# A change to a kernel

A Trainium2 kernel in raw Bass. Each change is traced through the code before it is run; then its result is given, and at the end why.

## The inputs

The reference program's inputs, by name, type and shape:

~~~text
x: float32 [8, 256, 256]
ctx_1024: float32 [8, 256, 256]
mask_BxSxS2_ik0: int32 [8, 256, 256]
L0_xattn_Wq: float32 [256, 256]
L0_xattn_Wk: float32 [256, 256]
L0_xattn_Wv: float32 [256, 256]
L0_xattn_bv: float32 [256]
L0_xattn_Wo: float32 [256, 256]
L0_xattn_bo: float32 [256]
L0_ffn_weight: float32 [256, 256]
L1_xattn_Wq: float32 [256, 256]
L1_xattn_bq: float32 [256]
L1_xattn_Wk: float32 [256, 256]
L1_xattn_bk: float32 [256]
L1_xattn_Wv: float32 [256, 256]
L1_xattn_bv: float32 [256]
L1_xattn_Wo: float32 [256, 256]
L1_xattn_bo: float32 [256]
L1_ffn_gate_w: float32 [16, 256]
L1_ffn_w_gate: float32 [16, 256, 128]
L1_ffn_w_up: float32 [16, 256, 128]
L1_ffn_w_down: float32 [16, 128, 256]
L1_ffn_ws_gate: float32 [256, 256]
L1_ffn_ws_up: float32 [256, 256]
L1_ffn_ws_down: float32 [256, 256]
L2_xattn_Wq: float32 [256, 256]
L2_xattn_bq: float32 [256]
L2_xattn_Wk: float32 [256, 256]
L2_xattn_bk: float32 [256]
L2_xattn_Wv: float32 [256, 256]
L2_xattn_bv: float32 [256]
L2_xattn_qn_scale: float32 [256]
L2_xattn_qn_bias: float32 [256]
L2_xattn_kn_scale: float32 [256]
L2_xattn_kn_bias: float32 [256]
L2_xattn_vn_scale: float32 [256]
L2_xattn_vn_bias: float32 [256]
L2_xattn_Wo: float32 [256, 256]
L2_xattn_bo: float32 [256]
L2_ffn_w_gate: float32 [1024, 256]
L2_ffn_w_up: float32 [1024, 256]
L2_ffn_w_down: float32 [256, 1024]
L3_ffn_qweights: int32 [6, 256, 256]
L3_ffn_scales: float32 [6, 256, 16]
L3_ffn_biases: float32 [6, 256]
L3_ffn_lora_a: float32 [6, 32, 256]
L3_ffn_lora_b: float32 [6, 256, 32]
L3_ffn_ln_gamma: float32 [3, 256]
L3_ffn_ln_beta: float32 [3, 256]
~~~

## The kernel

This version passes the check below. Parts that the changes do not touch are left out, as marked.

~~~python
from contextlib import ExitStack
import concourse.bass as bass
from concourse import mybir
F32 = mybir.dt.float32
BF16 = mybir.dt.bfloat16
I32 = mybir.dt.int32
ALU = mybir.AluOpType
ACT = mybir.ActivationFunctionType
AX = mybir.AxisListType
P = 128
B, S, D = 8, 256, 256
KT = D // P
H, DH = 16, 16
SJ = S // P
NT = B * SJ
E, TOP_K, INNER_E = 16, 2, 128
# ... lines 17 to 19 left out
GROUPS = 2
NB = B // GROUPS
GT = TOP_K * NB * S // P + E - 1
NTILE = GROUPS * GT
# ... lines 24 to 27 left out
HG = 4
HPG = H // HG
# ... lines 30 to 32 left out
NSPLIT = len(SPLIT_Q)
KROWS = NSPLIT * DH
KALL = KROWS + 2 * HPG
NEG = -1e30
SCALE = DH ** -0.5
ROUND = 1.5 * 2.0 ** 23
LN_EPS = 1e-5
L2_EPS = 1e-6
CLIP = 1e-5
Q_MAX = 127.0
W_L0Q, W_L0K, W_L0V, W_L0F, W_L1Q, W_L1K, W_L1V = range(7)
W_L2Q, W_L2K, W_L2V = range(3)
W_QKV = ((W_L0Q, W_L0K, W_L0V), (W_L1Q, W_L1K, W_L1V))
N_VEC1, N_VEC2, N_VEC = 4, 6, 12
V_BV, V_BO = (0, 2), (1, 3, 5)
V_L2BQ, V_L2BK, V_L2BV, V_L2VS, V_L2VB = range(5)
V_L3B = 6
C_L1BQ, C_L1BK, C_QS, C_QB, C_KS, C_KB, C_G, C_BETA = 0, 1, 2, 3, 4, 5, 6, 9
N_COL = 12
CAUSAL = (True, True, False, False)
def interleave(first, second, lead=3):
    order = [(first, b) for b in range(lead)]
    for b in range(lead, B):
        order += [(second, b - lead), (first, b)]
    return order + [(second, b) for b in range(B - lead, B)]
FIRST = ((0, 0), (0, 1), (0, 2), (1, 0), (0, 3), (1, 1), (1, 2), (1, 3),
         (0, 4), (0, 5), (0, 6), (1, 4), (0, 7), (1, 5), (1, 6), (1, 7))
# ... lines 60 to 72 stand in the diff
    n = SLOT[L, b] - 2
    return ORDER[n] if n >= 0 else None
class Signal:
    def __init__(self, sem, known, unit=1):
        self.sem, self.known, self.unit, self.order = sem, known, unit, {}
    def step(self, key):
        self.order.setdefault(key, len(self.order))
        return self.sem, self.unit
    def at(self, key):
        return self.sem, self.unit * (self.known.get(key, 0) + 1)
def time_of(L):
# ... lines 84 to 147 stand in the diff
    part.load(0, b)
# ... lines 149 to 216 stand in the diff
        yield 8.0 + 8.0 * n
        part.fill(n)
    for g in range(GROUPS):
        yield TILE_AT[g] - 6.0
        part.tile_experts(g)
        yield TILE_AT[g] - 4.5
        part.assign(g)
def tile(part, i):
    g, n = divmod(i, GT)
    t = TILE_AT[g] + n * TILE_STEP[g]
    yield t
# ... lines 228 to 246 stand in the diff
    t = MERGE_AT[g] + n * MERGE_STEP[g]
    yield t
    part.fetch(b)
    yield t + 6.0
# ... lines 251 to 259 stand in the diff
        part.raw_load(c)
        yield 98.0 + 12.0 * c
        part.raw_sum(c)
# ... lines 263 to 269 stand in the diff
        part.raw_round(c)
    yield LOW_AT
    part.low_load()
    for n in range(2 * NBLK):
        yield LOW_AT + 1.0 + 7.0 * n
        part.lora_load(n)
# ... lines 276 to 289 stand in the diff
    part.masks(b)
# ... lines 291 to 408 stand in the diff
    lanes += [tile(part, i) for i in range(NTILE)]
    lanes += [merge(part, b) for b in range(B)]
    for b in range(B):
        lanes += [f(part, b) for f in (before_first, between_first, after_first, shared_experts, loads_second,
                                       masks_second, query_second, keys_second, between_second, after_second, values_load)]
    for item in ORDER:
        lanes += [f(part, *item, hg) for f in (max_rows, head_group) for hg in range(HG)]
    due = {n: (next(lane), n) for n, lane in enumerate(lanes)}
    while due:
        t, n = min(due.values())
        clock[0] = t
        later = next(lanes[n], None)
        if later is None:
            del due[n]
        else:
            due[n] = (max(t, later), n)
def build(nc, known, x_d, ctx_t_d, ctx_d, mask_d, mask_t_d, w_d, wo_d, vec_d, col_d, gate_d,
          expert_d, wq_gate_d, wq_up_d, wq_down_d, w3_d, scale3_d, la_d, lb_d, out_d):
    made = {}
    with ExitStack() as ctx:
        def sb(name, shape, dt=F32):
            return ctx.enter_context(nc.sbuf_tensor(name, shape, dt))
        def signal(name, unit=1):
            made[name] = Signal(ctx.enter_context(nc.semaphore(name)), known.get(name, {}), unit)
            return made[name]
        w = sb("w", [P, 7, KT, D])
        w2 = sb("w2", [P, 3, KT, D])
# ... lines 436 to 453 left out
        xn_t = sb("xn_t", [P, B, KT, S])
        q_st = sb("q_st", [P, 2, H // 2, 2, S], BF16)
        k_st = sb("k_st", [P, 2, H // 2, 2, S], BF16)
        qf = sb("qf", [P, 2, 2, S])
        parts = sb("parts", [P, 3, 2, 2, S], BF16)
        v = sb("v", [P, 2, SJ, H, DPAD])
        probs = sb("probs", [P, 2 * HPG, SJ * S])
# ... lines 461 to 463 left out
        tri = sb("tri", [P, HG, HPG, 3])
        neg_max = sb("neg_max", [P, HG, HPG, SJ])
        max_parts = sb("max_parts", [P, HG, SJ, 2 * HPG], BF16)
        own = sb("own", [P, HPG], BF16)
        sum_inv = sb("sum_inv", [P, 2, SJ, HPG])
# ... lines 469 to 483 left out
        before = sb("before", [P, P])
        seen = sb("seen", [P, 3 * E])
# ... lines 486 to 494 left out
        owner = sb("owner", [P, GROUPS, E])
# ... lines 496 to 499 left out
        tile_diag = sb("tile_diag", [P, GT])
# ... lines 501 to 505 left out
        x_rows = [nc.dram_tensor(f"x_rows{g}", (GT * P, D), F32).ap() for g in range(GROUPS)]
        y_rows = [nc.dram_tensor(f"y_rows{g}", (GT * P, D), F32).ap() for g in range(GROUPS)]
# ... lines 508 to 537 left out
        def x_tile(i):
            return x_tiles[i // GT][:, i % RING, :]
        def y_tile(i):
            return y_tiles[i // GT][:, i % RING, :]
        def y_in(b, n):
            return x_tiles[b // NB][:, n % RING, :]
        def tile_rows(t, i):
            return t[i // GT][i % GT * P:(i % GT + 1) * P, :]
        def out_bias(L):
            return vec1[:, V_BO[L], :] if L < 2 else vec[:, V_BO[L], :]
        def mine(b):
            return slice(b * SJ, (b + 1) * SJ)
        def y_set(b):
            return y_sets[1 if b == B - 2 else 0]
        def h_of(b):
            return ctx_n[:, b % 3, :, :]
        def h_t(b):
            return xn_t[:, b % 2, :, :]
        def turned_of(p, b):
            if p == "l3f":
                return h_t(b)
            return xn_t[:, 2 if p == "l2a" else b % 6, :, :]
        NORMED = {"l0a": 0, "l0f": 1, "l1a": 1, "l1f": 2, "l2a": 0, "l2f": 1, "l3a": 2}
        def normed_of(p, b):
            return h_of(b) if p == "l3f" else xn[:, NORMED[p], :, :]
        def kind_of(p):
            return {"k": 1, "v": 2}.get(p, 0)
        ps = ctx.enter_context(nc.psum_tensor("ps", [P, 8, 512], F32))
        filled = [signal(f"filled{b}") for b in range(8)]
        drained = [signal(f"drained{b}") for b in range(8)]
        banks = {"s": (0, 1), "m": (2, 3), "c": (4, 5, 6, 7)}
        bank_of, held_by, clock = {}, {}, [0.0]
        drain_at = known.get("drain_at", {})
        new_drain_at = {}
        def claim(pe, key, use="c"):
            bank = bank_of[key] = min(banks[use], key=lambda n: (drain_at.get(held_by.get(n), -1e9), n))
            if bank in held_by:
                pe.wait_ge(*drained[bank].at(held_by[bank]))
            held_by[bank] = key
            drained[bank].step(key)
            return ps[:, bank, :]
        def tile_of(key):
            return ps[:, bank_of[key], :]
        def tile_filled(key):
            return filled[bank_of[key]].step(key)
        def tile_drained(key):
            new_drain_at[key] = clock[0]
            return drained[bank_of[key]].sem, 1
        def wait_filled(eng, key):
            eng.wait_ge(*filled[bank_of[key]].at(key))
        def wait_drained(eng, key):
            eng.wait_ge(*drained[bank_of[key]].at(key))
        def wait_all_drained(eng, keys):
            for key in {bank_of[key]: key for key in keys}.values():
                wait_drained(eng, key)
        load = {n: signal("load_" + n, 16) for n in (
            "w0", "w1", "w2", "w3", "w4", "w5", "w6", "w2nd", "wo", "vec1", "vec2", "vec3", "col", "gate",
            "low0", "low1", "low2", "low3", "low4", "low5")}
        const_ready = signal("const_ready")
        abs_sum = signal("abs_sum")
        sum_all = signal("sum_all")
        prep = signal("prep")
        raw_in = signal("raw_in", 16)
        round_in = signal("round_in", 16)
        lora_in = signal("lora_in", 16)
        x_in = [signal(f"x_in{r}", 16) for r in range(4)]
# ... lines 604 to 609 left out
        allot = signal("allot")
# ... lines 611 to 642 left out
        route = signal("route")
# ... lines 644 to 664 left out
        class Idle:
            load = ctx_load = mask_load = masks = ln = apply = turn = turned = k_out = k_hi = k_rest = q_out = q_hi = lambda *_: None
            q_rest = v_out = v_take = project_in = projected = project_out = project_add = ffn0 = ffn0_add = lambda *_: None
            logits = route = weigh = up = shared_tanh = shared_mult = shared_down = shared_add = sign = raw_load = raw_sum = raw_scale = raw_round = lambda *_: None
# ... lines 669 to 671 left out
            h_turned = store = score = exp = maxima = reduce = turn_max = rows = values = copy_output = output = lambda *_: None
            normalise = count = seen = allot = rows_begin = rows_at = allotted = place = scatter = fill = tile_experts = assign = gather = tile_turn = tile_turned = lambda *_: None
            tile_up = tile_tanh = tile_mult = tile_down = tile_out = tile_store = fetch = merge = lambda *_: None
        @block.tensor
        def _(pe):
            mm = nc.tensor.matmul
            pe.wait_ge(*const_ready.at("last"))
            def feature_out(key, weight, act_t):
                t = claim(pe, key)
# ... lines 681 to 685 left out
            def token_out(key, weight, act_t):
                t = claim(pe, key)
# ... lines 688 to 692 left out
            def turn_tokens(key, tok):
                t = claim(pe, key)
# ... lines 695 to 701 left out
            def score_for_max(L, b, hg, h4):
                r, h = side(L, b), hg * HPG + h4
                key = ("m", L, b, hg, h4)
                t = claim(pe, key, "m")
# ... lines 706 to 716 left out
            def score_for_exp(L, b, hg, h4):
                r, h = side(L, b), hg * HPG + h4
# ... lines 719 to 723 left out
                t = claim(pe, key, "s")
# ... lines 725 to 735 left out
            class Part(Idle):
# ... lines 737 to 742 left out
                    token_out(("v", L, b), w[:, W_QKV[L][2], :, :], ctx_t[:, b % 4, :, :])
                def token(what, b):
                    if what == "k":
                        pe.wait_ge(*load["w2nd"].at(0))
                        pe.wait_ge(*ctx_in[b % 4].at((2, b)))
                    if what == "q":
                        wait_drained(pe, ("xt", "l2a", b))
                        token_out(("q", 2, b), w2[:, W_L2Q, :, :], turned_of("l2a", b))
                    else:
                        token_out((what, 2, b), w2[:, W_L2K if what == "k" else W_L2V, :, :], ctx_t[:, b % 4, :, :])
                def token_turn(what, b):
                    pe.wait_ge(*ln_done.at((what, b, SJ - 1)))
                    turn_tokens((what + "t", b), toks[what])
                def turn(p, b):
                    pe.wait_ge(*ln_done.at((p, b, SJ - 1)))
                    turn_tokens(("xt", p, b), normed_of(p, b))
                def q_out(L, b):
                    wait_drained(pe, ("xt", f"l{L}a", b))
                    pe.wait_ge(*load[f"w{W_QKV[L][0]}"].at(0))
                    feature_out(("q", L, b), w[:, W_QKV[L][0], :, :], turned_of(f"l{L}a", b))
                def maxima(L, b, h):
                    if h == 0:
                        pe.wait_ge(*stacked["k"][side(L, b)].at((L, b, NSPLIT - 1)))
                        pe.wait_ge(*stacked["q"][side(L, b)].at((L, b, NSPLIT - 1)))
                        if L == 2:
                            pe.wait_ge(*mask_ready.at((b, 1)))
# ... lines 769 to 775 stand in the diff
                    last.then_inc(*tile_filled(("t", L, b, hg)))
                def score(L, b, h):
                    score_for_exp(L, b, *divmod(h, HPG))
                def values(L, b, hg):
                    r = side(L, b)
                    if hg == 0 and L < 2:
                        wait_drained(pe, ("v", L, b))
                    elif hg == 0:
                        pe.wait_ge(*v_ready.at((L, b, SJ - 1)))
                    t = claim(pe, ("o", L, b, hg))
                    wait_all_drained(pe, [("s", L, b, hg, h4) for h4 in range(HPG)])
                    for j in range(SJ):
                        skip = P if j and CAUSAL[L] else 0
                        for h4 in range(HPG):
                            last = mm(t[h4 * DPAD:(h4 + 1) * DPAD, skip:S], v[:, r, j, hg * HPG + h4, :],
                                      probs[:, (hg % 2) * HPG + h4, j * S:(j + 1) * S - skip],
                                      start=j == 0, stop=j == SJ - 1, tile_position=(0, h4 * DPAD),
                                      skip_group_check=True)
                    last.then_inc(*pv_done.step((L, b, hg)))
                def output(L, b, hg):
                    wait_drained(pe, ("o", L, b, hg))
                    t = claim(pe, ("ot", L, b, hg))
                    for a in range(SJ):
                        last = nc.tensor.transpose(t[:, a * P:(a + 1) * P], o_raw[:, hg % 2, a * P:(a + 1) * P], ident[:, :])
                    last.then_inc(*tile_filled(("ot", L, b, hg)))
                def project_in(L, b):
# ... lines 802 to 811 left out
                def logits(b):
                    wait_drained(pe, ("xt", "l1f", b))
                    pe.wait_ge(*load["gate"].at(0))
                    t = claim(pe, ("logit", b))
                    act_t = turned_of("l1f", b)
                    for a in range(SJ):
                        for kt in range(KT):
                            last = mm(t[:, a * E:(a + 1) * E], act_t[:, kt, a * P:(a + 1) * P], gate_w[:, kt, :],
                                      start=kt == 0, stop=kt == KT - 1)
                    last.then_inc(*tile_filled(("logit", b)))
                def count(b):
                    pe.wait_ge(*route.at(("chosen", b)))
                    t = claim(pe, ("cnt", b))
                    c = [chosen[:, b % 2, a, :] for a in range(SJ)]
                    mm(t[:, 0:E], before[:, :], c[0], start=True, stop=True)
                    mm(t[:, E:2 * E], before[:, :], c[1], start=True, stop=False)
                    mm(t[:, E:2 * E], ones[:, :], c[0], start=False, stop=True)
                    mm(t[:, 2 * E:3 * E], ones[:, :], c[0], start=True, stop=False)
                    mm(t[:, 2 * E:3 * E], ones[:, :], c[1], start=False, stop=True).then_inc(*tile_filled(("cnt", b)))
                def up(e, b):
                    wait_drained(pe, ("xt", "l1f", b))
                    pe.wait_ge(*shared_in.at(ES - 1))
                    t = claim(pe, ("eu", e, b))
# ... lines 835 to 840 left out
                def shared_down(b):
                    for e in range(E, ES):
                        wait_drained(pe, ("eu", e, b))
                    t = claim(pe, ("ed", b))
# ... lines 845 to 849 left out
                def assign(g):
                    pe.wait_ge(*plan.at(("diag", g)))
                    t = claim(pe, ("tile_e", g))
                    mm(t[:, 0:GT], ones[:, :], tile_diag[:, :], start=True, stop=True).then_inc(*tile_filled(("tile_e", g)))
                def tile_turn(i):
                    pe.wait_ge(*x_tile_in[i % RING].at(i))
                    t = claim(pe, ("gt", i))
# ... lines 857 to 859 left out
                def tile_up(i):
                    wait_drained(pe, ("gt", i))
                    pe.wait_ge(*w_tile_in[i % RING].at(i))
                    t = claim(pe, ("gu", i))
# ... lines 864 to 869 left out
                def tile_down(i):
                    wait_drained(pe, ("gu", i))
                    t = claim(pe, ("gd", i))
                    mm(t[:, 0:D], tile_act[:, i % 2, :], expert[:, i % RING, 2 * D:3 * D], start=True, stop=True).then_inc(
                        *tile_filled(("gd", i)))
                def raw_scale():
                    pe.wait_ge(*abs_sum.at(5))
                    t = claim(pe, "sum_all")
                    mm(t[:, 0:6], ones[:, :], wsum[:, :], start=True, stop=True).then_inc(*tile_filled("sum_all"))
                def lora(n):
                    pe.wait_ge(*lora_in.at((n, 3)))
                    t = claim(pe, ("lora", n))
# ... lines 882 to 884 left out
                def quantised(b):
                    pe.wait_ge(*xq_ready.at((b, SJ - 1)))
                    t = claim(pe, ("xq", b)).bitcast(BF16)
# ... lines 888 to 892 left out
                def hidden(T, c):
# ... lines 894 to 897 left out
                    for name, weight in (("hg", wq_gate), ("hu", wq_up)):
                        t = claim(pe, (name, T, c))
# ... lines 900 to 903 left out
                def down_turn(T):
                    a = T % SJ
                    pe.wait_ge(*hid_ready.at(T))
                    t = claim(pe, ("ht", T)).bitcast(BF16)
# ... lines 908 to 910 left out
                def down(T):
                    a = T % SJ
                    t = claim(pe, ("hd", T))
# ... lines 914 to 934 left out
            program(Part, clock)
        @block.scalar
        def _(act):
# ... lines 938 to 942 left out
            def split_hi(what, L, b):
                order = split_order[what]
                if order:
                    act.wait_ge(*part_lo.at((what, *order[-1])))
                    act.wait_ge(*stacked[what][side(*order[-1])].at((*order[-1], NSPLIT - 1)))
                order.append((L, b))
# ... lines 949 to 982 left out
            class Part(Idle):
# ... lines 984 to 989 left out
                def turned(p, b):
                    if (p, b) == ("l3f", 0):
                        act.wait_ge(*merged.at((B - 1, SJ - 1, TOP_K - 1)))
                    drain(("xt", p, b), turned_of(p, b))
                def apply(p, b):
# ... lines 995 to 1000 left out
                    if p != "l3f":
                        order = normed_order[NORMED[p]]
                        if order and order[-1][0] == "l2f":
                            act.wait_ge(*xq_ready.at((order[-1][1], SJ - 1)))
                        elif order:
                            wait_filled(act, ("xt", *order[-1]))
                        if order and order[-1][0] == "l1f":
                            act.wait_ge(*scattered.at((order[-1][1], SJ - 1, TOP_K - 1)))
                        order.append((p, b))
                    normalise(p, b, x[:, mine(b), :], normed_of(p, b), heads_last=p == "l3a")
                def exp(L, b, h):
                    width = SJ * S - P if CAUSAL[L] else SJ * S
                    hg, h4 = divmod(h, HPG)
                    key = ("s", L, b, hg, h4)
                    wait_filled(act, key)
                    nc.scalar.activation(probs[:, (hg % 2) * HPG + h4, 0:width], tile_of(key)[:, 0:width],
# ... lines 1017 to 1021 left out
                def rows(L, b, hg):
# ... lines 1023 to 1025 left out
                    nc.scalar.activation(out, tile_of(key)[KROWS:KALL, 0:S].unsqueeze(1).to_broadcast([2 * HPG, HPG, S]),
                                         ACT.Copy).then_inc(*tile_drained(key))
                def own_rows(r):
                    act.wait_ge(*const_ready.at("own"))
                    for hg in range(HG):
                        done = nc.scalar.activation(k_st[KROWS:KALL, r, 2 * hg:2 * hg + 2, :, :].rearrange("r h m t -> r (h m) t"),
                                                    own[KROWS:KALL, :].unsqueeze(2).to_broadcast([2 * HPG, HPG, S]), ACT.Copy)
# ... lines 1033 to 1035 left out
                def route(b):
                    act.wait_ge(*route.at(("shift", b)))
                    nc.scalar.activation(logit[:, b % 2, :, :], logit[:, b % 2, :, :], ACT.Exp).then_inc(*route_exp.step(b))
# ... lines 1039 to 1055 left out
                def tile_out(i):
                    if i == GT:
                        wait_filled(act, ("ed", B - 1))
                    if i % GT >= RING:
# ... lines 1060 to 1066 left out
                def hidden_tanh(T, c):
                    b, a = divmod(T, SJ)
                    act.wait_ge(*quant.at(("half_gate", b)))
                    if (T, c) == (0, 0):
                        act.wait_ge(*merged.at((NB - 1, SJ - 1, TOP_K - 1)))
                        for i in range(GT - RING, GT):
# ... lines 1073 to 1076 left out
                    nc.scalar.activation(hid[a][:, c * 512:(c + 1) * 512], tile_of(("hg", T, c)), ACT.Tanh,
                                         scale=half_gate[:, T:T + 1]).then_inc(*hid_tanh.step((T, c)))
# ... lines 1079 to 1090 left out
            program(Part, clock)
        @block.vector
        def _(dve):
# ... lines 1094 to 1132 left out
            def wait_x(p, b):
# ... lines 1134 to 1137 left out
                elif p == "l1a":
# ... lines 1139 to 1145 left out
            class Part(Idle):
                def masks(b):
                    dve.wait_ge(*mask_in.at((b, 1)))
                    if b > 1:
                        wait_filled(dve, ("s", 2, b - 2, HG - 1, HPG - 1))
# ... lines 1151 to 1197 left out
                def reduce(L, b, h):
                    hg, h4 = divmod(h, HPG)
                    key = ("m", L, b, hg, h4)
                    wait_filled(dve, key)
                    if CAUSAL[L]:
                        V.tensor_reduce(tri[:, hg, h4, :], tile_of(key)[:, 0:3 * P].rearrange("p (j t) -> p j t", t=P),
                                        AX.X, ALU.max, negate=True).then_inc(*tile_drained(key))
                    else:
                        V.tensor_reduce(neg_max[:, hg, h4, :], tile_of(key).rearrange("p (j t) -> p j t", j=SJ),
                                        AX.X, ALU.max, negate=True).then_inc(*tile_drained(key))
                    if h4 < HPG - 1:
                        return
                    wait_drained(dve, key)
                    if CAUSAL[L]:
                        V.tensor_tensor(neg_max[:, hg, :, :], tri[:, hg, :, 0:SJ], tri[:, hg, :, 0:3:2], ALU.min).then_inc(
                            *max_least.step((L, b, hg)))
                        dve.wait_ge(*max_least.at((L, b, hg)))
                    full = neg_max[:, hg, :, :].rearrange("p h j -> p j h")
                    hi, lo = [max_parts[:, hg, :, n * HPG:(n + 1) * HPG] for n in range(2)]
                    V.tensor_copy(hi, full).then_inc(*max_hi.step((L, b, hg)))
                    dve.wait_ge(*max_hi.at((L, b, hg)))
                    V.tensor_tensor(lo, full, hi, ALU.subtract).then_inc(*max_made.step((L, b, hg)))
                def normalise(L, b, hg):
# ... lines 1221 to 1231 left out
                    out = o_tok[:, r, :, hg * HPG * DH:(hg + 1) * HPG * DH].rearrange("p a (h d) -> p a h d", d=DH)
                    V.tensor_tensor(out, t[:, :, :, 0:DH], inv.unsqueeze(3).to_broadcast([P, SJ, HPG, DH]), ALU.mult).then_inc(
# ... lines 1234 to 1242 left out
                def route(b):
                    r = b % 2
                    lg = logit[:, r, :, :]
                    wait_filled(dve, ("logit", b))
                    V.tensor_copy(lg, tile_of(("logit", b))[:, 0:SJ * E].rearrange("p (t e) -> p t e", e=E)).then_inc(
                        *tile_drained(("logit", b)))
                    wait_drained(dve, ("logit", b))
                    V.tensor_reduce(lneg[:, r, :], lg, AX.X, ALU.max).then_inc(*route.step(("max", b)))
                    dve.wait_ge(*route.at(("max", b)))
                    V.tensor_tensor(lg, lg, lneg[:, r, :].unsqueeze(2).to_broadcast([P, SJ, E]),
                                    ALU.subtract).then_inc(*route.step(("shift", b)))
                def weigh(b):
                    r = b % 2
                    lg, sc = logit[:, r, :, :], score[:, r, :, :]
                    dve.wait_ge(*route_exp.at(b))
                    V.tensor_reduce(lsum[:, r, :], lg, AX.X, ALU.add).then_inc(*route.step(("sum", b)))
                    dve.wait_ge(*route.at(("sum", b)))
                    V.reciprocal(lsum[:, r, :], lsum[:, r, :]).then_inc(*route.step(("inverse", b)))
                    dve.wait_ge(*route.at(("inverse", b)))
                    V.tensor_tensor(sc[:, :, 0:E], lg, lsum[:, r, :].unsqueeze(2).to_broadcast([P, SJ, E]),
                                    ALU.mult).then_inc(*route.step(("score", b)))
                    dve.wait_ge(*route.at(("score", b)))
                    for a in range(SJ):
                        V.max(top[:, r, a, :], sc[:, a, 0:E]).then_inc(*route.step(("top", b, a)))
                    dve.wait_ge(*route.at(("top", b, SJ - 1)))
                    V.tensor_copy(wanted[:, r, :, 0:TOP_K], top[:, r, :, 0:TOP_K]).then_inc(*route.step(("wanted", b)))
                    dve.wait_ge(*route.at(("wanted", b)))
                    for a in range(SJ):
                        V.match_replace(marked[:, r, a, :], wanted[:, r, a, :], sc[:, a, :], 2.0).then_inc(*route.step(("mark", b, a)))
                    dve.wait_ge(*route.at(("mark", b, SJ - 1)))
                    V.tensor_scalar(chosen[:, r, :, :], marked[:, r, :, 0:E], 1.5, None, ALU.is_ge).then_inc(*route.step(("chosen", b)))
                def seen(b):
                    if b:
                        dve.wait_ge(*allot.at(("count", b - 1)))
                        dve.wait_ge(*allot.at(("at", b - 1)))
                    wait_filled(dve, ("cnt", b))
                    V.tensor_copy(seen[:, :], tile_of(("cnt", b))[:, 0:3 * E]).then_inc(*tile_drained(("cnt", b)))
                def place(b):
                    r, mine_b = b % 2, mine(b)
                    rows, sc = spot[:, r, :, :], score[:, r, :, :]
                    dve.wait_ge(*allot.at(("spot", b)))
# ... lines 1284 to 1293 left out
                def tile_experts(g):
                    dve.wait_ge(*allot.at(("owner", (g + 1) * NB - 1)))
                    V.tensor_reduce(tile_e[:, :], owner[:, g, :], AX.X, ALU.add).then_inc(*plan.step(("expert", g)))
                    dve.wait_ge(*plan.at(("expert", g)))
                    V.tensor_scalar(tile_diag[:, :], ident[:, 0:GT], tile_e[:, 0:1], None, ALU.mult).then_inc(*plan.step(("diag", g)))
                def assign(g):
                    wait_filled(dve, ("tile_e", g))
                    V.tensor_scalar(w_row[:, g * GT:(g + 1) * GT], tile_of(("tile_e", g))[:, 0:GT], float(P), lane_no[:, 0:1],
# ... lines 1302 to 1394 left out
                    V.scalar_tensor_tensor(cs, cs, 1.0, tile_of(("hg", T, c)), ALU.add, ALU.mult).then_inc(*tile_drained(("hg", T, c)))
# ... lines 1396 to 1437 left out
            program(Part, clock)
        @block.gpsimd
        def _(pool):
# ... lines 1441 to 1447 left out
            for name, out, value in (("ident", ident[:, :], 0.0), ("ident_b", ident_b[:, :], 0.0), ("ds", diag_s[:, :, :], 0.0),
                                     ("dt", diag_t[:, :, :], 0.0), ("v", v[:, :, :, :, :], 0.0), ("ones", ones[:, :], 1.0), ("half", neg_half[:, :], -0.5),
# ... lines 1450 to 1472 left out
            G.tensor_tensor(own[KROWS:KALL, :], ident_b[KROWS:KALL, KROWS:KROWS + HPG], ident_b[KROWS:KALL, KROWS + HPG:KALL],
# ... lines 1474 to 1487 left out
            class Part(Idle):
# ... lines 1489 to 1492 left out
                def turned(p, b):
                    if p in ("l0a", "l1a", "l2a"):
# ... lines 1495 to 1500 left out
                def allot(b):
                    def done(inst, key):
                        inst.then_inc(*allot.step((key, b)))
                        pool.wait_ge(*allot.at((key, b)))
                    old, new = (b + 1) % 2, b % 2
                    wait_drained(pool, ("cnt", b))
                    if b and b % NB == 0:
                        for key, out in (("cnt0", cnt[:, old, :]), ("nblk0", nblk[:, old, :]), ("move0", move[:, 0, :]), ("free0", free[:, :])):
                            done(G.memset(out, 0.0), key)
                    done(G.tensor_tensor(cnt[:, new, :], cnt[:, old, :], seen[:, 2 * E:3 * E], ALU.add), "count")
                    done(G.tensor_scalar(nblk[:, new, :], cnt[:, new, :], (P - 1) / 2.0, 1.0 / P, ALU.add, ALU.mult), "share")
                    done(G.tensor_scalar(nblk[:, new, :], nblk[:, new, :], ROUND, None, ALU.add), "round")
                    done(G.tensor_scalar(nblk[:, new, :], nblk[:, new, :], ROUND, None, ALU.subtract), "blocks")
                    done(G.tensor_tensor(blocks[:, 0, 8:8 + E], nblk[:, new, :], nblk[:, old, :], ALU.subtract), "more")
                    for n in range(4):
                        d = 1 << n
                        done(G.tensor_tensor(blocks[:, (n + 1) % 2, 8:8 + E], blocks[:, n % 2, 8:8 + E], blocks[:, n % 2, 8 - d:8 + E - d],
                                             ALU.add), ("upto", n))
                def rows_begin(b):
                    def done(inst, key):
                        inst.then_inc(*allot.step((key, b)))
                        pool.wait_ge(*allot.at((key, b)))
                    old = (b + 1) % 2
                    for n in range(2):
                        done(G.tensor_scalar(begin[:, n, :], blocks[:, 0, 7 + n:7 + n + E], free[:, 0:1], None, ALU.add), ("begin", n))
                    done(G.tensor_copy(free[:, :], begin[:, 1, E - 1:E]), "free")
                    done(G.tensor_tensor(move[:, 1, :], begin[:, 0, :], nblk[:, old, :], ALU.subtract), "fresh")
                    done(G.tensor_scalar(move[:, 1, :], move[:, 1, :], float(P), 1.0, ALU.mult, ALU.add), "move")
                    done(G.tensor_tensor(move[:, 1, :], move[:, 1, :], move[:, 0, :], ALU.subtract), "change")
                def rows_at(b):
                    def done(inst, key):
                        inst.then_inc(*allot.step((key, b)))
                        pool.wait_ge(*allot.at((key, b)))
# ... lines 1534 to 1537 left out
                    done(G.tensor_tensor(rows, seen[:, 0:SJ * E].rearrange("p (a e) -> p a e", e=E), each(cnt[:, old, :]), ALU.add), "at")
# ... lines 1539 to 1546 left out
                def allotted(b):
                    def done(inst, key):
                        inst.then_inc(*allot.step((key, b)))
                        pool.wait_ge(*allot.at((key, b)))
# ... lines 1551 to 1559 left out
                    done(G.tensor_tensor(owner[:, b // NB, :], owner[:, b // NB, :], less[:, 1, :], ALU.add), "owner")
                def scatter(b):
# ... lines 1562 to 1565 left out
                    for a in range(SJ):
                        for k in range(TOP_K):
                            G.indirect_dma_start(x_rows[b // NB], bass.IndirectOffsetOnAxis(ap=dest[:, b * SJ + a, k:k + 1], axis=0),
                                                 xn[:, NORMED["l1f"], a, :], None).then_inc(*scattered.step((b, a, k)))
                def gather(i):
                    if i % GT == 0:
                        wait_drained(pool, ("tile_e", i // GT))
# ... lines 1573 to 1576 left out
                def fetch(b):
                    g = b // NB
                    if b % NB == 0:
                        wait_filled(pool, ("gt", (g + 1) * GT - 1))
                        for i in range((g + 1) * GT - RING, (g + 1) * GT):
                            pool.wait_ge(*y_out[i % RING].at(i))
                    for a in range(SJ):
                        for k in range(TOP_K):
                            T = b * SJ + a
                            n = T * TOP_K + k
                            if b % NB:
# ... lines 1588 to 1601 left out
            program(Part, clock)
        @block.sync
        def _(sp):
# ... lines 1605 to 1636 left out
            def stack(what, L, b, st, split):
                before = same_side_before(L, b)
                if before:
                    wait_filled(sp, ("s", *before, HG - 1, HPG - 1))
# ... lines 1641 to 1649 left out
            class Part(Idle):
# ... lines 1651 to 1653 left out
                def ctx_load(b):
                    if b == 0:
                        sp.wait_ge(*x_bias.at((1, B - 1)))
                        wait_drained(sp, ("v", 1, B - 1))
# ... lines 1658 to 1660 left out
                def mask_load(b):
                    if b == 2:
                        sp.wait_ge(*prep.at(("max", 5)))
                    elif b == NB:
# ... lines 1665 to 1669 left out
                def fill(n):
# ... lines 1671 to 1673 left out
                    some = x_rows[g].rearrange("(p n) d -> p (n d)", p=P)[:, c * 3 * KT * D:min((c + 1) * 3 * KT, GT) * D]
                    sp.dma_start(some, wo[:, :, :, :].rearrange("p n k o -> p (n k o)")[:, 0:some.shape[1]]).then_inc(*filling.step(n))
                def gather(i):
                    if i % GT == 0:
                        sp.wait_ge(*scattered.at(((i // GT + 1) * NB - 1, SJ - 1, TOP_K - 1)))
                    if i == GT:
                        wait_filled(sp, ("ed", B - 1))
                    if i % GT >= RING:
# ... lines 1682 to 1711 left out
                def lora_load(n):
                    if n:
                        wait_drained(sp, ("lora", n - 1))
                    else:
                        sp.wait_ge(*mask_ready.at((NB - 1, 1)))
# ... lines 1717 to 1730 left out
            program(Part, clock)
            sp.wait_ge(stored.sem, stored.unit * B)
    return {**{n: s.order for n, s in made.items()}, "drain_at": new_drain_at}
def heads_inside(a, axis):
    import numpy as np
    shape = a.shape
    a = a.reshape(*shape[:axis], H // 2, 2, DH, *shape[axis + 1:])
    return np.ascontiguousarray(np.moveaxis(a, axis, axis + 2)).reshape(shape)
def lay_out(t):
# ... lines 1740 to 1743 left out
    def batches(a):
        return a.reshape(B, SJ, P, -1).transpose(0, 2, 1, 3).reshape(B, P, -1)
# ... lines 1746 to 1773 left out
    ctx_t = heads_inside(ctx, 2).reshape(B, S, KT, P).transpose(0, 3, 2, 1).reshape(B, P, -1)
# ... lines 1775 to 1785 left out
def kernel(**inputs):
    import numpy as np
    import concourse.bacc as bacc
    from concourse.bass_utils import run_bass_kernel_spmd
    arrays = lay_out(inputs)
    known, found = None, {}
    while known != found:
# ... lines 1793 to 1796 left out
        out = nc.dram_tensor("out", (B, P, SJ, D), F32, kind="ExternalOutput").ap()
        found = build(nc, known, *args, out)
    r = run_bass_kernel_spmd(nc, [{f"in_{n}": a for n, a in arrays.items()}], core_ids=[0])
    out = np.asarray(r.results[0]["out"]).reshape(B, P, SJ, D)
    return np.ascontiguousarray(out.transpose(0, 2, 1, 3)).reshape(B, S, D)
~~~

## The check

Each version is built for the chip and then run in the instruction-level simulator with its race detector on. The run must end, and the outputs must be finite and agree with the reference within bounds. A version can fail by a data race, a semaphore race, a deadlock, NaN or inf, wrong values, a read of memory that it has not written, or a refusal by the build. The simulator fills memory that was never written with NaN and refuses most reads of bytes that still belong to an earlier tile.

## Change 1, to the kernel above

~~~diff
--- before.py
+++ after.py
@@ -60,13 +60,15 @@
 HALVES = (list(FIRST), interleave(2, 3))
 ORDER = HALVES[0] + HALVES[1]
 SLOT = {item: n for n, item in enumerate(ORDER)}
-TIME = (27.0, 36.0)
+TIME = (32.0, 42.0)
+LEAD = (7, 6)
 SECOND_AT = 16 * TIME[0] + 9.0
 START = {item: n * TIME[0] if n < 2 * B else SECOND_AT + (n - 2 * B) * TIME[1] for item, n in SLOT.items()}
-TILE_AT, TILE_STEP = (256.0, 472.0), (3.1, 2.6)
-MERGE_AT, MERGE_STEP = (361.0, 565.0), (8.0, 5.0)
+TILE_AT = [START[1, (g + 1) * NB - 1] + TIME[0] + 42.0 for g in range(GROUPS)]
+TILE_STEP = (3.5, 3.2)
+MERGE_AT, MERGE_STEP = [TILE_AT[g] + GT * TILE_STEP[g] + 12.0 for g in range(GROUPS)], (8.0, 5.0)
 LOW_AT = TILE_AT[1] + GT * TILE_STEP[1] + 9.0
-LEAD = 7
+ROUND_AT = (START[1, B - 1] - 20.0, START[1, B - 1] + TIME[0] + 14.0)
 def side(L, b):
     return SLOT[L, b] % 2
 def same_side_before(L, b):
@@ -84,64 +86,66 @@
     return TIME[L // 2]
 def heads(part, half):
     order = HALVES[half]
-    T = TIME[half]
-    for u in range(-LEAD, len(order) * H):
+    T, lead = TIME[half], LEAD[half]
+    for u in range(-lead, len(order) * H):
         t = START[order[0]] + u * T / H
         yield t
         if u >= 0:
             part.score(*order[u // H], u % H)
-        if u + LEAD < len(order) * H:
-            part.maxima(*order[(u + LEAD) // H], (u + LEAD) % H)
-        yield t + 0.5
+        if u + lead < len(order) * H:
+            part.maxima(*order[(u + lead) // H], (u + lead) % H)
+        yield t + 0.6
         if u >= 0:
             part.exp(*order[u // H], u % H)
-        if u + LEAD < len(order) * H:
-            part.reduce(*order[(u + LEAD) // H], (u + LEAD) % H)
+        if u + lead < len(order) * H:
+            part.reduce(*order[(u + lead) // H], (u + lead) % H)
 def max_rows(part, L, b, hg):
     T = time_of(L)
-    t = START[L, b] + (hg * HPG + HPG - 1 - LEAD) * T / H
-    yield t + 1.9
+    t = START[L, b] + (hg * HPG + HPG - 1 - LEAD[L // 2]) * T / H
+    yield t + 3.4
     part.turn_max(L, b, hg)
-    yield t + 2.7
+    yield t + 4.2
     part.rows(L, b, hg)
 def head_group(part, L, b, hg):
     T = time_of(L)
     t = START[L, b] + (hg * HPG + HPG - 1) * T / H
-    yield t + 2.4
+    yield t + 2.8
     part.values(L, b, hg)
-    yield t + 3.8
+    yield t + 4.4
     part.copy_output(L, b, hg)
-    yield t + 4.8
+    yield t + 5.6
     part.output(L, b, hg)
-    yield t + 5.6
+    yield t + 6.4
     part.normalise(L, b, hg)
 def stacks(part, L, b):
     j = START[L, b] - time_of(L)
     yield j + 0.6
     part.k_out(L, b)
-    yield j + 2.2
+    yield j + 2.8
     part.k_hi(L, b)
-    yield j + 3.0
+    yield j + 3.6
     part.k_rest(L, b)
-    yield j + 4.6
+    yield j + 5.0
     part.q_out(L, b)
-    yield j + 6.2
+    yield j + 7.2
     part.q_hi(L, b)
-    yield j + 7.0
+    yield j + 8.0
     part.q_rest(L, b)
-    yield j + 8.2
+    yield j + 9.4
     part.v_out(L, b)
-    yield j + 10.4
+    yield j + 11.8
     part.v_take(L, b)
 def norm(part, p, b, t):
     yield t
     part.ln(p, b)
-    yield t + 2.6
+    yield t + 3.0
     part.apply(p, b)
-    yield t + 4.2
+    yield t + 4.8
     part.turn(p, b)
-    yield t + 5.4
+    yield t + 5.8
     part.turned(p, b)
+NORM = 7.0
+OUT = 12.4
 def before_first(part, b):
     j = START[0, b]
     yield j - 3 * TIME[0]
@@ -149,68 +153,69 @@
     yield from norm(part, "l0a", b, j - 1.5 * TIME[0])
     yield from stacks(part, 0, b)
 def project(part, L, b):
-    t = START[L, b] + time_of(L) + 5.4
+    t = START[L, b] + time_of(L) + 6.2
     yield t
     part.project_in(L, b)
-    yield t + 1.2
+    yield t + 1.4
     part.projected(L, b)
-    yield t + 2.4
+    yield t + 2.6
     part.project_out(L, b)
-    yield t + 4.6
+    yield t + 5.0
     part.project_add(L, b)
 def between_first(part, b):
-    t = START[0, b] + TIME[0] + 10.1
+    t = START[0, b] + TIME[0] + OUT
     yield from project(part, 0, b)
     yield from norm(part, "l0f", b, t)
-    yield t + 6.6
+    yield t + NORM
     part.ffn0(b)
-    yield t + 8.8
+    yield t + NORM + 2.4
     part.ffn0_add(b)
-    yield from norm(part, "l1a", b, t + 8.9)
+    yield from norm(part, "l1a", b, t + NORM + 3.2)
     yield from stacks(part, 1, b)
 def after_first(part, b):
-    t = START[1, b] + TIME[0] + 10.1
+    t = START[1, b] + TIME[0] + OUT
     yield from project(part, 1, b)
     yield from norm(part, "l1f", b, t)
+    t += NORM
+    yield t
+    part.logits(b)
+    yield t + 1.6
+    part.route(b)
+    yield t + 3.4
+    part.weigh(b)
+    yield t + 5.6
+    part.count(b)
     yield t + 6.6
-    part.logits(b)
-    yield t + 7.8
-    part.route(b)
+    part.seen(b)
+    yield t + 7.4
+    part.allot(b)
     yield t + 9.4
-    part.weigh(b)
+    part.rows_begin(b)
     yield t + 11.4
-    part.count(b)
-    yield t + 12.2
-    part.seen(b)
-    yield t + 13.0
-    part.allot(b)
-    yield t + 15.0
-    part.rows_begin(b)
-    yield t + 17.0
     part.rows_at(b)
-    yield t + 19.0
+    yield t + 13.4
     part.place(b)
-    yield t + 19.4
+    yield t + 13.8
     part.allotted(b)
-    yield t + 21.6
+    yield t + 16.0
     part.scatter(b)
 def shared_experts(part, b):
-    s = START[1, b] + TIME[0] + 10.1 + 8.6
+    s = START[1, b] + TIME[0] + OUT + NORM + 2.0
     yield s
     part.up(E, b)
-    yield s + 2.0
+    yield s + 2.2
     part.up(E + 1, b)
-    yield s + 2.2
+    yield s + 2.4
     part.shared_tanh(E, b)
-    yield s + 2.9
+    yield s + 3.2
     part.shared_mult(E, b)
-    yield s + 4.2
+    yield s + 4.6
     part.shared_tanh(E + 1, b)
-    yield s + 4.9
+    yield s + 5.4
     part.shared_mult(E + 1, b)
-    yield s + 6.4
+    yield s + 7.2
     part.shared_down(b)
-    yield s + 8.6
+    yield s + 9.6
     part.shared_add(b)
 def routed(part):
     for n in range(12):
@@ -228,19 +233,19 @@
     part.gather(i)
     yield t + 6.0
     part.tile_turn(i)
-    yield t + 6.6
+    yield t + 6.8
     part.tile_turned(i)
-    yield t + 7.3
+    yield t + 7.6
     part.tile_up(i)
-    yield t + 8.5
+    yield t + 9.2
     part.tile_tanh(i)
-    yield t + 9.0
+    yield t + 9.8
     part.tile_mult(i)
-    yield t + 10.0
+    yield t + 11.4
     part.tile_down(i)
-    yield t + 10.6
+    yield t + 12.4
     part.tile_out(i)
-    yield t + 11.2
+    yield t + 13.0
     part.tile_store(i)
 def merge(part, b):
     g, n = divmod(b, NB)
@@ -251,9 +256,9 @@
     part.merge(b)
 def prepare(part):
     for r in range(2):
-        yield -26.0 + 8.0 * r
+        yield -30.0 + 8.0 * r
         part.own_rows(r)
-    yield -17.0
+    yield -19.0
     part.sign()
     for c in range(6):
         yield 88.0 + 12.0 * c
@@ -263,7 +268,7 @@
     yield 172.0
     part.raw_scale()
     for c in range(6):
-        t = 392.0 + 9.0 * c if c < 4 else 447.0 + 9.0 * (c - 4)
+        t = ROUND_AT[c // 4] + 9.0 * (c % 4)
         yield t - 6.0
         part.round_load(c)
         yield t
@@ -276,14 +281,13 @@
         yield LOW_AT + 7.0 + 7.0 * n
         part.lora(n)
 def loads_second(part, b):
-    j, T = START[2, b], TIME[1]
-    yield j - 3.0 * T
+    yield START[2, b] - 3.0 * TIME[1]
     part.load(2, b)
 def masks_second(part, b):
     j, T = START[2, b], TIME[1]
     t = 50.0 + 20.0 * b if b < 2 else max(j - 1.65 * T, START[2, b - 2] + T + 2.0)
     if b > 3:
-        t = max(t, LOW_AT + 60.0)
+        t = max(t, LOW_AT + 56.0)
     yield t - 10.0
     part.mask_load(b)
     yield t
@@ -291,118 +295,119 @@
 def query_second(part, b):
     t = START[2, b] - 2 * TIME[1]
     yield from norm(part, "l2a", b, t)
-    yield t + 6.6
+    yield t + NORM
     part.token("q", b)
-    yield t + 8.8
+    yield t + 9.4
     part.token_bias("q", b)
-    yield t + 12.0
+    yield t + 13.4
     part.apply("q", b)
 def keys_second(part, b):
     t = START[2, b] - 2 * TIME[1]
     j = t + TIME[1]
-    yield t + 12.5
+    yield t + 14.0
     part.token("k", b)
-    yield t + 14.7
+    yield t + 16.4
     part.token_bias("k", b)
-    yield t + 18.0
+    yield t + 20.4
     part.apply("k", b)
-    yield t + 21.0
+    yield t + 24.0
     part.token("v", b)
-    yield t + 23.2
+    yield t + 26.4
     part.token_bias("v", b)
-    yield t + 26.5
+    yield t + 30.4
     part.apply("v", b)
     yield j + 0.6
     part.token_turn("k", b)
     yield j + 1.8
     part.token_hi("k", b)
-    yield j + 3.4
+    yield j + 4.0
     part.token_rest("k", b)
-    yield j + 4.6
+    yield j + 5.4
     part.token_turn("q", b)
-    yield j + 5.8
+    yield j + 6.6
     part.token_hi("q", b)
-    yield j + 7.4
+    yield j + 8.8
     part.token_rest("q", b)
-    yield j + 10.0
+    yield j + 11.4
     part.value_scale(b)
 def between_second(part, b):
-    t, k = START[2, b] + TIME[1] + 10.1, START[3, b] - TIME[1]
+    t, k = START[2, b] + TIME[1] + OUT, START[3, b] - TIME[1]
     yield from project(part, 2, b)
     yield t
     part.ln("l2f", b)
-    yield t + 2.6
+    yield t + 3.0
     part.apply("l2f", b)
-    yield t + 4.2
+    yield t + 5.0
     part.quantise(b)
-    yield t + 7.4
+    yield t + 8.8
     part.quantised(b)
-    yield t + 8.2
+    yield t + 9.8
     part.quantised_copy(b)
     for a in range(SJ):
-        T, s = b * SJ + a, t + 9.2 + 7.5 * a
+        T, s = b * SJ + a, t + 11.2 + 8.0 * a
         for c in range(2):
-            yield s + 2.2 * c
+            yield s + 2.6 * c
             part.hidden(T, c)
-            yield s + 2.2 * c + 0.9
+            yield s + 2.6 * c + 1.4
             part.hidden_tanh(T, c)
-            yield s + 2.2 * c + 1.8
+            yield s + 2.6 * c + 2.4
             part.hidden_mult(T, c)
-        yield s + 4.8
+        yield s + 6.8
         part.hidden_quant(T)
     for a in range(SJ):
-        T, s = b * SJ + a, t + 23.0 + 4.0 * a
+        T, s = b * SJ + a, t + 22.6 + 8.0 * a
         yield s
         part.down_turn(T)
-        yield s + 0.9
+        yield s + 1.2
         part.down_copy(T)
-        yield s + 2.2
+        yield s + 2.8
         part.down(T)
-        yield s + 3.4
+        yield s + 4.2
         part.down_add(T)
-    yield t + 31.0
+    t += 35.4
+    yield t
     part.ln("l3a", b)
-    yield t + 33.6
+    yield t + 3.0
     part.apply("l3a", b)
-    yield max(k + 0.6, t + 33.8)
+    yield max(k + 0.6, t + 3.2)
     part.k_hi(3, b)
-    yield max(k + 1.8, t + 34.0)
+    yield max(k + 1.8, t + 3.6)
     part.k_rest(3, b)
-    yield max(k + 4.6, t + 35.4)
+    yield max(k + 4.6, t + 4.8)
     part.turn("l3a", b)
-    yield max(k + 5.8, t + 36.6)
+    yield max(k + 5.8, t + 5.8)
     part.q_hi(3, b)
-    yield max(k + 6.6, t + 37.4)
+    yield max(k + 6.8, t + 6.8)
     part.q_rest(3, b)
-    yield max(k + 8.6, t + 39.0)
+    yield max(k + 9.0, t + 9.0)
     part.v_take(3, b)
 def after_second(part, b):
-    t = START[3, b] + TIME[1] + 5.0
+    t = START[3, b] + TIME[1] + 6.6
     yield from norm(part, "l3f", b, t)
     for n in range(NBLK):
-        s = t + 6.6 + 15.4 * n
+        s = t + NORM + 18.6 * n
         yield s
         part.block_in(n, b)
-        yield s + 2.2
+        yield s + 2.4
         part.block_bias(n, b)
-        yield s + 4.9
+        yield s + 6.2
         part.apply(("y", n), b)
-        yield s + 6.5
+        yield s + 8.0
         part.block_turn(n, b)
-        yield s + 7.7
+        yield s + 9.2
         part.block_gelu(n, b)
-        yield s + 9.2
+        yield s + 12.4
         part.block_out(n, b)
-        yield s + 11.4
+        yield s + 14.8
         part.block_add(n, b)
         if n < NBLK - 1:
-            yield s + 12.6
+            yield s + 16.0
             part.h_turn(n + 1, b)
-            yield s + 14.0
+            yield s + 17.2
             part.h_turned(n + 1, b)
     part.store(b)
 def values_load(part, b):
-    yield max(START[3, b] - 2.5 * TIME[1], START[3, b - 3] + TIME[1] + 60.0 if b > 2 else 0.0)
+    yield max(START[3, b] - 2.5 * TIME[1], START[3, b - 3] + TIME[1] + 72.0 if b > 2 else 0.0)
     part.ctx_load(b)
 def program(part, clock):
     lanes = [heads(part, 0), heads(part, 1), routed(part), prepare(part)]
@@ -769,7 +774,7 @@
                     score_for_max(L, b, *divmod(h, HPG))
                 def turn_max(L, b, hg):
                     pe.wait_ge(*max_made.at((L, b, hg)))
-                    t = claim(pe, ("t", L, b, hg), "m")
+                    t = claim(pe, ("t", L, b, hg))
                     for j in range(SJ):
                         last = mm(t[KROWS:KALL, j * P:(j + 1) * P], max_parts[:, hg, j, :], ident_b[:, :],
                                   start=True, stop=True, tile_position=(0, KROWS), skip_group_check=True)
~~~

### Trace

1. Hunks in order.
 - Constants: `TIME` (27,36)→(32,42); `LEAD` is now per half, (7,6); `TILE_AT`, `MERGE_AT` and `ROUND_AT` are derived from `START`.
 - `heads`, `max_rows`, `head_group`, `stacks`, `norm`: later offsets, same calls.
 - `project`, `between_first`, `after_first`, `shared_experts`, `tile`, `prepare`: later offsets, same calls.
 - Second-half lanes: offsets. `masks_second` floor is `LOW_AT + 56.0`; `values_load` floor is +72.
 - `turn_max`: the claim loses `"m"`, so the ("t",…) tile moves from banks 2,3 to banks 4 to 7. No shape, buffer or semaphore is added.

2. Constants by hand. In `FIRST`, (1,3) is slot 7 and (1,7) slot 15, so their starts are 224 and 480. `SECOND_AT` = 16·32+9 = 521. `GT` = 2·4·256/128+15 = 31. `TILE_AT` = 224+32+42 = 298 and 480+74 = 554. `MERGE_AT` = 298+108.5+12 = 418.5 and 554+99.2+12 = 665.2. `LOW_AT` = 662.2. Every name is defined before use: `START` precedes `TILE_AT`, and `LOW_AT` uses the new lists.

3. Does any tile lane begin before its plan? For b=3, `after_first` has t = 224+32+12.4+7 = 275.4, so `allotted` is at 289.2 and `scatter` at 291.4. `tile_experts(0)` is at 292, `assign(0)` at 293.5, the first gather at 298. For b=7 scatter is at 547.4 and `tile_experts(1)` at 548. The data is held by `dve.wait_ge(*allot.at(("owner", (g + 1) * NB - 1)))` and the wait on `scattered`; the schedule puts producers first, so neither wait points forward.

4. Does `fetch` wait on a later store? The last store of group 0 is at 298+105+13 = 416, the first fetch at 418.5; group 1 has 663 and 665.2. `pool.wait_ge(*y_out[i % RING].at(i))` refers backwards. The last merge is at 665.2+15+6 = 686.2, and `turned("l3f", 0)`, which waits for it, is at 647+42+6.6+5.8 = 701.4. `l2a` of b=4 starts at 773−84 = 689, after merge 4 at 671.2.

5. Quantising. Rounds run at 460, 469, 478, 487, 526 and 535. The last `v_take` of layer 1 is at 448+11.8 = 459.8, and the last `project_add` at 480+32+6.2+5 = 523.2. The fifth `round_load`, at 520, now precedes `project_out` at 520.8, where 441 followed 439.8 before. Could SP stall for good there? Its waits are left out. An SP wait on that matmul would close a cycle only if the matmul needed something issued by SP in those 0.8 units, and no printed line shows such a need.

6. Normalised-row slots. Slot 2 holds l1f and l3a. `scatter` falls 23 after the l1f norm, and the next l1f `apply` is at least 32+3 after; `act.wait_ge(*scattered.at(...))` closes it. For l3a, b=2 applies at 605+89.8+3 = 697.8 and turns at 773+4.6 = 777.6; b=3 applies at 781.8. For b=1 the turn is at 693.6, before 697.8. So `wait_filled(act, ("xt", *order[-1]))` never waits on a later-issued turn. Slot 1: l0f turns at +4.8, l1a applies at +13.2; other items lie 32 away.

7. Stacks. (2,0) in slot 16 shares a side with (1,6), whose last score is at 448+30 = 478; `token_hi` is at 480.8. (3,0): `q_rest` at 610.8+6.8 = 617.6, first maxima at 647−6·2.625 = 631.25. Splits stay in slot order: (2,2) from 563, (3,0) from 614, (2,3) from 647.

8. Masks and context. `masks(4)` is at max(703.7, 649, 718.2) = 718.2, before its maxima at 757. `mask_load(4)` at 708.2 follows `lora` n=5 (if `NBLK` is 3, as six `low` loads suggest) at 704.2. `values_load` 3 is at max(794, 761) = 794. With `NBLK` 3 the final `block_add` of b−3 falls at start+42+65.6, before +72.

9. Moved claim: correctness of data. `reduce` writes `max_parts[:, hg]` with no printed wait on the former `turn_max`. Is that write-after-read open? `wait_filled(dve, key)` waits for a later score matmul. The Trainium skill's TensorE page says MATMULs start and complete in program order, so its increment implies the older turn finished reading. Sharing a bank was not what ordered it. `rows` uses `tile_of(key)` and `wait_drained` follows `bank_of[key]`, so names follow the new bank; the PE program is built first and fills `bank_of`. The skill's PSUM page makes a bank × quadrant the unit of collision; `claim` waits for the old holder's drain before the bank is written.

10. Moved claim: deadlock over four banks? All engines are built in one clock order, so a wait on an earlier-clock drain points backwards; a claim with all four banks live points forward. First group at 407.6: `eu` 16 (405.4–408.6), `gu` 29 (407.1–409.3) and `gd` 28 (407.4–408.4) are live, and the second `eu` takes the fourth bank. The next `o` is at 408.8, after 408.4.

11. Second group with `hidden`. At 586.6 `hg`,`hu` are claimed; `ot` runs 586.975–587.775, `gu` starts at 587.2, `gd` at 587.8, just after `ot` drains. At 590.025 comes the moved `t`, with `hg`,`hu` live, then `gu` at 590.4: four. `t` drains at 590.825, before `gd` at 591.0.

12. At 594.6 `gu` (593.6–595.8) and `gd` (594.2–595.2) are live and `hidden` takes two more. `values` claims a fifth at 594.675, and by `drain_at` waits for `gd`, drained by `tile_out` at 595.2. Does ACT reach it? Between them ACT has `exp` at 595.1, fed by a score issued at 594.5, before the PE wait. `gd` itself was issued at 594.2. The wait clears and only stalls. The `gt` claim at 595.2 then waits for `gu`, drained at 595.8 by `tile_mult`; DVE's `reduce` at 595.1 comes from a maxima issued at 594.5, also earlier. No cycle there.

13. Fixed point. `drain_at` depends on the clock, not on the bank chosen, so a rebuild settles. Freeing banks 2,3 from `t` leaves only maxima there, drained 0.6 after issue.

14. Weighing. No wrong access follows from the printed lines. The riskiest change is the extra `t` load on banks 4 to 7; `pe.wait_ge(*drained[bank].at(held_by[bank]))` orders reuse, and the one overcommit traced resolves. What remains is a forward-wait cycle at an untraced spot, or an ordering in a left-out line that rested on the old times. The forecast is a pass, with deadlock as the likeliest alternative.

Verdict before the run: it passes the check (chance of passing: 66 in 100).

### Result

The version deadlocked.

~~~text
DeadlockException: Deadlock detected!
simulate(): machine quiescent with 11 timeline(s) still parked — deadlock:
  Core 0: PE waits for ACT, ACT waits for PE.
  Core 0: PE is stuck at I-6659 (Matmult, kernel.py:878): drained5 (Sem113) is 145 and must be >= 146. ACT I-12840 (Activation, kernel.py:1067) would add 1, but ACT is stuck at it; 104 more instructions would add to it.
  Core 0: ACT is stuck at I-12840 (Activation, kernel.py:1067): filled5 (Sem105) is 121 and must be >= 122. PE I-6659 (Matmult, kernel.py:878) would add 1, but PE is stuck at it; 84 more instructions would add to it.
  Core 0: DVE is stuck at I-17185 (TensorScalarPtr, kernel.py:1311): tile_tanh_done (Sem169) is 52 and must be >= 53. ACT I-12843 (Activation, kernel.py:1059) would add 1, but comes 2 instructions after I-12840, where ACT is stuck; 9 more instructions would add to it.
  Core 0: PL is stuck at I-20935 (RegisterMove, just before kernel.py:1580): filled5 (Sem105) is 121 and must be >= 122. PE I-6659 (Matmult, kernel.py:878) would add 1, but PE is stuck at it; 84 more instructions would add to it.
  Core 0: SP is stuck at I-22298 (DMACopy, kernel.py:1691): drained5 (Sem113) is 145 and must be >= 147. ACT I-12840 (Activation, kernel.py:1067) would add 1, but ACT is stuck at it; 104 more instructions would add to it.
~~~

## Trying a fix

PE 878 is likely `tile_down`: its `("gd", 51)` needs `drained5` 146. ACT 1067 is `tile_out(51)`, waiting for that fill; DVE 1311, likely `tile_mult(52)`, wants `tile_tanh_done` 53, two instructions behind it. At 629.4 banks 4 to 7 hold `hg` and `hu` (628.6–631.0), `gu` 52 (628.8–631.0) and `v` of (2,3) (629.0–631.4). So `gd` takes `gu` 52's bank. Its drain follows `tile_tanh(52)`, at 630.4 behind `tile_out(51)`: a cycle. The changed `TIME`, `TILE_AT`, `TILE_STEP` and tile, `token` and hidden offsets align these claims. One cure is to give `gd` a bank never held by a later tile's `gu`. Banks 2 and 3, vacated by `t`, supply it: one maximum lives 0.6 and one `gd` 1.0.

~~~diff
--- before.py
+++ after.py
@@ -875,5 +875,5 @@
                 def tile_down(i):
                     wait_drained(pe, ("gu", i))
-                    t = claim(pe, ("gd", i))
+                    t = claim(pe, ("gd", i), "m")
                     mm(t[:, 0:D], tile_act[:, i % 2, :], expert[:, i % RING, 2 * D:3 * D], start=True, stop=True).then_inc(
                         *tile_filled(("gd", i)))
~~~

At most one maximum and one `gd` are live in banks 2 and 3, since tiles step by at least 3.2, so neither claim waits forward. In banks 4 to 7 overcommits remain, as at 630.4, 636.8, 640.0 and 653.2, but each chosen drain there rests on PE work issued earlier. No buffer or space is added. The risk is a cycle in left-out lanes, or an ordering that rested on the old bank; a pass is likelier. Chance of passing: 77 in 100.

The patched version passed the check.

The run confirms that moving `gd` removes the hang and that nothing else fails; nothing was run on a chip. Left-out lines were guessed at, some of them marked "likely". "So `gd` takes `gu` 52's bank" is not shown: `hg`, `hu` and `gu` tie at 631.0. The list of overcommits omits `v`'s at 629.0. Banks 2 and 3 no longer serve maxima alone. `claim` still takes held banks, for `gt` at 630.4 too.

## Why change 1 failed

The rule, from `claim`: waiting for a drain scheduled after the claim is safe only if that drain depends on nothing that PE issues after the claim and on nothing queued behind an instruction that needs such work, a consumer of the claiming tile among them. Whichever of the three tied banks `claim` took, the result is the same, since the tile lane is built first on a tie and a drain of hg or hu then sits on DVE behind `tile_mult(52)`.

Before the change the matching `gd` was claimed at 534.0, when hg and hu were due at 534.1, ahead of its own `tile_out` at 534.6. A chip would hang too: the Trainium skill's pages on PSUM and TensorE have the ACT and DVE queues strictly FIFO and MATMULs in program order (not run).

The trace in hindsight. What step 12 says of 594.675 holds, but it is only a sample: it found one overcommit there, wrote "The wait clears and only stalls", and step 14 let it stand for the schedule. Step 10 had named the danger, "a claim with all four banks live points forward", but the clock near 629 was never visited, and the `token` claims were left out of every bank count. `part.token("v", b)` at `t + 24.0` gives 629.0 for b=3.

With the banks near 629 counted as full, the offsets in group 1, where tiles step by 3.2, show the rest, all from tile i's start: `tile_up(i+1)` at t+10.8, `tile_down(i)` at t+11.4, `tile_out(i)` and `tile_tanh(i+1)` both at t+12.4, and `tile_mult(i+1)` at t+13.0.

Step 14 called the moved `t` tile the riskiest change. No `t` tile is live at 629.4, so the new offsets suffice, and the patched version passes with `t` still in banks 4 to 7. Step 1 also listed `prepare` under later offsets, but its `own_rows` and `sign` moved earlier (from -26 to -30 and from -17 to -19), which plays no part in this hang.

To carry over. When a hand-timed schedule over in-order engines is retimed, list every claim of the shared bank pool around each peak. For each claim that must wait for a later drain, follow that drain's producers to see whether any of them is issued on PE after the claim, or queues behind an instruction that needs the claiming tile or later PE work.
